# Wait placement on the sync queue for the second- and third-convolution input loads (`load2`, `load3`)

A Trainium2 kernel in raw Bass, reviewed for correctness before it was run.

## The reference

~~~python
import numpy as np
import jax
import jax.numpy as jnp
def _softmax(x, axis=-1):
    return jax.nn.softmax(x, axis=axis)
def _gelu(x):
    return jax.nn.gelu(x, approximate=True)
def _silu(x):
    return jax.nn.silu(x)
def _sigmoid(x):
    return jax.nn.sigmoid(x)
def _layernorm(x, axis=-1, eps=1e-5):
    m = jnp.mean(x, axis=axis, keepdims=True)
    v = jnp.var(x, axis=axis, keepdims=True)
    return (x - m) / jnp.sqrt(v + eps)
def _scatter_add(tgt, idx, src, axis=0):
    return tgt.at[idx].add(src)
def _segment_sum(src, seg, n):
    return jax.ops.segment_sum(src, seg, n)
kernel_name = 'mk_conv_preact_d4_conv_nchw16_449c52'
def setup_inputs(seed: int = 0):
    np.random.seed(seed)
    _w = jnp.asarray
    def _rec_inputs():
        import jax
        import jax.numpy as jnp
        _gk = jax.random.key(seed)
        x = -0.000125 + 0.9999 * jax.random.normal(jax.random.fold_in(_gk, 1), (8, 16, 512, 512), jnp.float32)
        return x
    x = _rec_inputs()
    def _L0_conv_setup():
        import jax, jax.numpy as jnp
        import numpy as np
        from jax import lax
        K = 3
        P = 1
        _CONV_PAD = K - 1 - P
        def _rconv(a, w):
            return lax.conv_general_dilated(a, w, window_strides=(1, 1), padding=[(_CONV_PAD, _CONV_PAD), (_CONV_PAD, _CONV_PAD)], dimension_numbers=('NCHW', 'OIHW', 'NCHW'))
        key = jax.random.key(seed)
        k1, k2, k3, k4, k5 = jax.random.split(key, 5)
        N, C_IN, C_OUT, H, W = (8, 16, 16, 512, 512)
        x = jax.random.normal(k1, (N, C_IN, H, W), dtype=jnp.float32)
        scale = 1.0 / np.sqrt(C_IN * K * K)
        w_real = jax.random.normal(k2, (C_IN, C_OUT, K, K), dtype=jnp.float32) * scale
        w_imag = jax.random.normal(k3, (C_IN, C_OUT, K, K), dtype=jnp.float32) * scale
        b_real = jax.random.normal(k4, (C_OUT,), dtype=jnp.float32) * scale
        b_imag = jax.random.normal(k5, (C_OUT,), dtype=jnp.float32) * scale
        return {'x': x, 'w_real': w_real, 'w_imag': w_imag, 'b_real': b_real, 'b_imag': b_imag}
    _L0_conv_all = _L0_conv_setup()
    _L0_conv_in = {k: v for k, v in _L0_conv_all.items() if k in ('w_real', 'w_imag', 'b_real', 'b_imag', )}
    del _L0_conv_all
    def _L1_conv_setup():
        import jax, jax.numpy as jnp
        import numpy as np
        key = jax.random.key(seed)
        uvs = jax.random.normal(key, (16, 16, 512, 256), dtype=jnp.float32)
        return {'uvs': uvs}
    _L1_conv_all = _L1_conv_setup()
    _L1_conv_in = {k: v for k, v in _L1_conv_all.items() if k in ()}
    del _L1_conv_all
    def _L2_conv_setup():
        import jax, jax.numpy as jnp
        import numpy as np
        B, CIN, COUT, H, W_ = (8, 16, 16, 1024, 1024)
        KH = KW = 3
        PH = PW = 1
        key = jax.random.key(seed)
        kx, kw = jax.random.split(key)
        x = jax.random.normal(kx, (B, CIN, H, W_), dtype=jnp.float32)
        Wt = jax.random.normal(kw, (COUT, CIN, KH, KW), dtype=jnp.float32) * 0.1
        return {'x': x, 'W': Wt}
    _L2_conv_all = _L2_conv_setup()
    _L2_conv_in = {k: v for k, v in _L2_conv_all.items() if k in ('W', )}
    del _L2_conv_all
    def _L3_conv_setup():
        import jax, jax.numpy as jnp
        import numpy as np
        from jax import lax
        C_OUT, C_IN, KH, KW = (16, 16, 3, 3)
        STRIDE = (1, 1)
        PADDING = ((1, 1), (1, 1))
        DILATION = (1, 1)
        key = jax.random.key(seed)
        kx, kw = jax.random.split(key)
        x = jax.random.normal(kx, (8, C_IN, 512, 512), dtype=jnp.float32)
        weight = jax.random.normal(kw, (C_OUT, C_IN * KH * KW), dtype=jnp.float32) * 0.1
        return {'x': x, 'weight': weight}
    _L3_conv_all = _L3_conv_setup()
    _L3_conv_in = {k: v for k, v in _L3_conv_all.items() if k in ('weight', )}
    del _L3_conv_all
    return {
        "x": x,
        "L0_conv_w_real": _L0_conv_in["w_real"],
        "L0_conv_w_imag": _L0_conv_in["w_imag"],
        "L0_conv_b_real": _L0_conv_in["b_real"],
        "L0_conv_b_imag": _L0_conv_in["b_imag"],
        "L2_conv_W": _L2_conv_in["W"],
        "L3_conv_weight": _L3_conv_in["weight"],
    }
def reference(x, L0_conv_w_real, L0_conv_w_imag, L0_conv_b_real, L0_conv_b_imag, L2_conv_W, L3_conv_weight):
    import jax
    import jax.numpy as jnp
    def _L0_conv_ref(x, w_real, w_imag, b_real, b_imag):
        import jax, jax.numpy as jnp
        import numpy as np
        from jax import lax
        K = 3
        P = 1
        _CONV_PAD = K - 1 - P
        def _rconv(a, w):
            return lax.conv_general_dilated(a, w, window_strides=(1, 1), padding=[(_CONV_PAD, _CONV_PAD), (_CONV_PAD, _CONV_PAD)], dimension_numbers=('NCHW', 'OIHW', 'NCHW'))
        X = jnp.fft.rfftn(x, axes=(-2, -1), norm='backward')
        Xr, Xi = (jnp.real(X), jnp.imag(X))
        wr = jnp.transpose(jnp.flip(w_real, axis=(-2, -1)), (1, 0, 2, 3))
        wi = jnp.transpose(jnp.flip(w_imag, axis=(-2, -1)), (1, 0, 2, 3))
        Yr = _rconv(Xr, wr) - _rconv(Xi, wi) + b_real[:, None, None]
        Yi = _rconv(Xr, wi) + _rconv(Xi, wr) + b_imag[:, None, None]
        Y = lax.complex(Yr, Yi)
        return jnp.fft.irfftn(Y, axes=(-2, -1), norm='backward')
    def _L1_conv_ref(uvs):
        import jax, jax.numpy as jnp
        import numpy as np
        u, v = jnp.split(uvs, 2, axis=1)
        left_gate = jax.nn.relu(jnp.sign(jnp.einsum('bkmd,bkd->bkm', u, v.sum(axis=2))))[..., None]
        right_gate = jax.nn.relu(jnp.sign(jnp.einsum('bknd,bkd->bkn', v, u.sum(axis=2))))[..., None]
        return jnp.concatenate([left_gate * u, right_gate * v], axis=1)
    def _L2_conv_ref(x, W):
        import jax, jax.numpy as jnp
        import numpy as np
        B, CIN, COUT, H, W_ = (8, 16, 16, 1024, 1024)
        KH = KW = 3
        PH = PW = 1
        return jax.lax.conv_general_dilated(x, W, window_strides=(1, 1), padding=((PH, PH), (PW, PW)), dimension_numbers=('NCHW', 'OIHW', 'NCHW'))
    def _L3_conv_ref(x, weight):
        import jax, jax.numpy as jnp
        import numpy as np
        from jax import lax
        C_OUT, C_IN, KH, KW = (16, 16, 3, 3)
        STRIDE = (1, 1)
        PADDING = ((1, 1), (1, 1))
        DILATION = (1, 1)
        w = weight.reshape(C_OUT, C_IN, KH, KW)
        out = lax.conv_general_dilated(x, w, window_strides=STRIDE, padding=PADDING, rhs_dilation=DILATION, dimension_numbers=('NCHW', 'OIHW', 'NCHW'), feature_group_count=1)
        return out
    def _gn(v, G=8, eps=1e-5):
        B_, C_, H_, W_ = v.shape
        g = v.reshape(B_, G, C_ // G, H_, W_)
        m = jnp.mean(g, axis=(2, 3, 4), keepdims=True)
        s = jnp.var(g, axis=(2, 3, 4), keepdims=True)
        return ((g - m) / jnp.sqrt(s + eps)).reshape(v.shape)
    def _ln_c(v, eps=1e-6):
        m = jnp.mean(v, axis=1, keepdims=True)
        s = jnp.var(v, axis=1, keepdims=True)
        return (v - m) / jnp.sqrt(s + eps)
    def _ln_t(v, eps=1e-5):
        m = jnp.mean(v, axis=-1, keepdims=True)
        s = jnp.var(v, axis=-1, keepdims=True)
        return (v - m) / jnp.sqrt(s + eps)
    def _to_tokens(v):
        B_, C_, H_, W_ = v.shape
        return v.reshape(B_, C_, H_ * W_).transpose(0, 2, 1)
    def _from_tokens(t, like):
        B_, C_, H_, W_ = like.shape
        return t.transpose(0, 2, 1).reshape(B_, C_, H_, W_)
    x = x + _L0_conv_ref(_gn(x), L0_conv_w_real, L0_conv_w_imag, L0_conv_b_real, L0_conv_b_imag)
    x = x + _L1_conv_ref(_gn(x))
    x = x + _L2_conv_ref(_gn(x), L2_conv_W)
    x = x + _L3_conv_ref(_gn(x), L3_conv_weight)
    return x
_drawn_inputs = setup_inputs
def setup_inputs(seed=0):
    import zlib
    import numpy as np
    out = dict(_drawn_inputs(seed))
    spreads = {}
    factors = {'L0_conv_b_real': 200.0, 'L0_conv_b_imag': 200.0}
    for name, (base, spread) in spreads.items():
        noise = np.random.default_rng([zlib.crc32(name.encode()), seed]).standard_normal(out[name].shape)
        drawn = base * np.exp(spread * noise) if base else spread * noise
        out[name] = jnp.asarray(drawn.astype(out[name].dtype))
    for name, factor in factors.items():
        out[name] = (out[name] * factor).astype(out[name].dtype)
    return out
~~~

## The kernel before

This version passed the check below.

Parts that the change does not touch are left out, as marked.

~~~python
from contextlib import ExitStack
import numpy as np
import concourse.bass as bass
from concourse import mybir
F32 = mybir.dt.float32
ALU = mybir.AluOpType
ACT = mybir.ActivationFunctionType
AX_X = mybir.AxisListType.X
B, C, N = 8, 16, 512
P = 128
HP = P // 2
ROWS = 8
STRIPS = N // ROWS
UNROLL = 4
TILES = 4
TM = P // TILES
EPS = 1e-5
HALF = N // 2
NG = 24
HW_ = HALF + NG
AHEAD = 5 * UNROLL
COUTS = 4
STORES = 16 * STRIPS // COUTS
PAIRS = STRIPS // 2
GROUP = 4
GROUPS = STRIPS // GROUP
LOADS = 12 * 16
RING = 8 * TILES * (HALF + 2)
DOT_CREDIT = 2
DOTS, DVE_DOTS = 8, 5
OTHERS = DOTS - DVE_DOTS
FREE = 1
MIXED_CREDIT = STRIPS + UNROLL
CONV_CREDIT = 3 * UNROLL + 1
PAIR_CREDIT = 5
A_CREDIT = 4
ZERO_ROW = 96
AXB, AXC, AXS = 0, 1, 2
ZR = 96
def conv_in(r, c, q):
    return HP * q + C * r + c
def tables():
# ... lines 43 to 58 left out
    for k in range(4):
        rows = split[k * P:(k + 1) * P]
        cols = n[1::2] if k < 2 else n[::2]
        hil_t[:, k, :HALF] = hil[rows][:, cols]
        hil_t[:, k, HALF:] = g[rows]
# ... lines 64 to 107 left out
    bias_rows[64:64 + C, 0] = (split == 0)
    bias_rows[64:64 + C, 1] = -hil[0][split]
    f = lambda a: np.ascontiguousarray(a, dtype=np.float32)
    return {
        "t_eye": f(np.eye(P)), "t_hil": f(hil_t), "t_fix": f(mean_fix), "t_trig": f(trig_cols),
        "t_strip": f(strip), "t_gsel": f(gsel), "t_zsel": f(zsel), "t_fold": f(fold), "t_partner": f(partner),
        "t_eye_mix": f(eye_mix), "t_eye_conv": f(eye_conv), "t_small": f(small), "t_bias": f(bias_rows),
    }
def placed(w_real, w_imag, b_real, b_imag, w2, w3):
    w = np.stack([w_real, w_imag])[:, :, :, ::-1, ::-1]
    w = w.transpose(1, 3, 4, 0, 2)
    mix = np.zeros((P, 3, 3, 2, HP), np.float32)
    uw = np.zeros((ZR, 3, 3, 2, C), np.float32)
    for c in range(C):
        for half in range(2):
            for r in range(4):
                mix[HP * half + C * r + c, :, :, :, C * r:C * r + C] = w[c]
        for k in range(3):
            uw[32 * k + c] = w[c]
    bias = np.zeros((P, 2), np.float32)
    bias[64:64 + C, 0] = b_real
    bias[64:64 + C, 1] = b_imag
    taps = (((1, 0),), ((0, 1), (1, 2)), ((0, 0), (1, 1)), ((0, 2),))
    convs = np.zeros((P, 2, 4, TM), np.float32)
    for l, wt in enumerate((w2, w3.reshape(C, C, 3, 3))):
        for m, pairs in enumerate(taps):
            for q, kw in pairs:
                for r in range(2):
                    for kh in range(3):
                        for c in range(C):
                            convs[conv_in(r + kh, c, q), l, m, C * r:C * r + C] = wt[:, c, kh, kw]
    return {"w_mix": mix, "w_u": uw, "w_bias": bias, "w_conv": convs}
class Steps:
    def __init__(self, eng, sem, base):
        self.eng, self.sem, self.base, self.n = eng, sem, base, 0
    def did(self, ins):
        ins.then_inc(self.sem, 1)
        self.n += 1
    def settle(self):
        self.eng.wait_ge(self.sem, self.base + self.n)
    def then(self, ins):
        self.did(ins)
        self.settle()
DVE_B = 15
MOMENTS = 5
Z_STEPS = 31
DVE_PREPS = 47
def program(nc, x, t_eye, t_hil, t_fix, t_trig, t_strip, t_gsel, t_zsel, t_fold, t_partner, t_eye_mix,
            t_eye_conv, t_small, t_bias, w_mix, w_u, w_bias, w_conv, out):
    with ExitStack() as ctx:
        def sb(name, *shape):
            return ctx.enter_context(nc.sbuf_tensor(name, list(shape), F32))
        def sem(name):
            return ctx.enter_context(nc.semaphore(name))
        in3 = nc.dram_tensor("in3", [2, ROWS, C, STRIPS + 2, HALF], F32).ap()
        ps = ctx.enter_context(nc.psum_tensor("ps", [P, 8, 512], F32))
        BU = (0, 1, 7)
        BT, BH, BP, BE, BZ = 0, 1, 3, 6, 7
        stat = ps[:, BE, 16:32]
        eye = sb("eye", P, P)
        hil = sb("hil", P, 4, HW_)
        fix = sb("fix", P, NG)
        trig = sb("trig", P, 2, N)
        gsel = sb("gsel", P, 128 + 128 + ZR + 128)
        fold = sb("fold", P, ZR)
        zz = sb("zz", P, N)
        zsel = sb("zsel", ZR, P + ZR)
        partner = sb("partner", P, P)
        small = sb("small", P, 1)
        bias_w = sb("bias_w", P, 2)
        mix_base = sb("mix_base", P, 3, 2, 3, HP)
        mix_s = sb("mix_s", P, 3, 2, 3, HP)
        eye_mix = sb("eye_mix", P, 2, 3, HP)
        u_base = sb("u_base", ZR, 6, 48)
        conv_w = sb("conv_w", P, 2, 4, TM)
        conv_eye = sb("conv_eye", P, 2, 4, TM)
        conv_s = sb("conv_s", P, 4, TM)
        x1f = sb("x1", P, STRIPS * N)
        x1 = x1f[:].rearrange("p (q s w) -> p q s w", q=2, s=STRIPS)
        xin = sb("xin", P, UNROLL, N)
        cout = xin
        pair_out = xin[:].rearrange("p k w -> p (k w)").rearrange("p (b q k w) -> p b q k w", b=2, q=2, k=2)
        shared = sb("shared", P, RING)
        cin = shared[:, 0:2 * TILES * GROUP * HALF].rearrange("p (e t k w) -> p e t k w", e=2, t=TILES, k=GROUP)
        taken = 0
        def part(pattern, **dims):
            nonlocal taken
            size = int(np.prod(list(dims.values())))
            taken += size
            assert taken <= RING
            return shared[:, taken - size:taken].rearrange(pattern, **dims)
        stack = part("p (b g w) -> p b g w", b=2, g=2, w=N)
        xa = part("p (k w) -> p k w", k=UNROLL, w=N)
        xt = part("p (a b) -> p a b", a=4, b=P)
        product = shared[:, 0:OTHERS * N].rearrange("p (b w) -> p b w", b=OTHERS)
        junk = part("p (q w) -> p (q w)", q=2, w=HALF)
        wst = part("p (o g a m) -> p o g a m", o=2, g=2, a=3, m=HP)
        strip = part("p (k w) -> p k w", k=UNROLL, w=P + 4 + HP)
        vy = sb("vy", P, N)[:]
        zt = sb("zt", P, 4, ZR)[:]
        acc = sb("acc", P, N)[:]
        gp = sb("gp", P, 2, NG)
        gt = sb("gt", P, NG)
        gst = sb("gst", P, 2, 2, 12)
        ev_e = sb("ev_e", P, 2, 6)
        work = sb("work", P, 2, N)
        vc, vs = (work[:, k, :] for k in range(2))
        colv = vs
        u = sb("u", P, N)
        cols = sb("cols", P, 8, STRIPS)
        vec = sb("vec", P, 32)
        red = sb("red", P, DOTS)
        s_const = sem("constants_loaded")
        s_setup = sem("setup_steps")
        s_based = sem("setup_done")
        s_pool = sem("pool_zeroed")
        a_loaded = [sem(f"a_loaded{k}") for k in range(UNROLL)]
        a_table = [sem(f"a_table{k}") for k in range(UNROLL)]
        a_squared, a_projected = sem("a_squared"), sem("a_projected")
        z_steps = sem("z_steps")
        v_xsq = sem("x_squares")
        d_prep, v_var, a_root = sem("dve_prep_steps"), sem("var_ready"), sem("root_ready")
        a_kept, p_zt = sem("column_sums_kept"), sem("pe_zt")
        p_stat, p_zin, p_zh, p_u = sem("pe_stat"), sem("pe_zin"), sem("pe_zh"), sem("pe_u")
        v_sums0, v_zt, v_scaled, v_z, v_u = sem("sums0"), sem("zt_ready"), sem("mix_scaled"), sem("z_ready"), sem("u_ready")
        x_loaded = [sem(f"x_loaded{k}") for k in range(UNROLL)]
        turned, xt_ready, h_done, h_ready = sem("turned"), sem("xt_ready"), sem("h_done"), sem("h_ready")
        g_taken, g_ready, w_ready, e_done = sem("g_taken"), sem("g_ready"), sem("w_ready"), sem("e_done")
        pc_done, ps_done, mixed = sem("pc_done"), sem("ps_done"), sem("mixed")
        b_steps, y_done, y_squared, y_added = sem("b_steps"), sem("y_done"), sem("y_squared"), sem("y_added")
        acc_zero = sem("acc_zeroed")
        v_sums1, p_stat1, v_colv = sem("sums1"), sem("pe_stat1"), sem("colv_ready")
        dotted, dots_kept = sem("dotted"), sem("dots_kept")
        multiplied, a_dotted = sem("multiplied"), sem("dotted_by_act")
        v_sums2, p_stat2, v_conv2 = sem("sums2"), sem("pe_stat2"), sem("conv2_weights")
        gated, v_gates = sem("gated"), sem("gates_ready")
        c_stored = [sem(f"c_stored{h}") for h in range(COUTS // 2)]
        c_loaded = [sem(f"conv_group_loaded{e}") for e in range(2)]
        d_top, d_bottom = sem("row_above_loaded"), sem("row_below_loaded")
        edged = sem("edge_columns_fixed")
        v_pad3, pad3_stored = sem("pad3_ready"), sem("pad_rows3_stored")
        convolved, evicted, c_squared, c_reduced = sem("convolved"), sem("evicted"), sem("c_squared"), sem("c_reduced")
        v_sums3, p_stat3, v_conv3, p_bias3, v_bias3 = sem("sums3"), sem("pe_stat3"), sem("conv3_weights"), sem("pe_bias3"), sem("bias3")
        block = ctx.enter_context(nc.Block())
        MEAN, RS, NEGM, VAR, MZ, MEANP, SV, BIAS3, EDGE = 0, 1, 2, 3, 5, 6, 7, 9, 10
        ST, ST1, CM, XSQ, ZSUM, ZV = 12, 14, 16, 17, 18, 20
        def v1(k, p0=0, p1=P):
            return vec[p0:p1, k:k + 1]
        assert STRIPS % UNROLL == 0 and UNROLL == GROUP == COUTS
        G_OUT, G_CIN, G_Z, G_PART = (0, 128), (128, 256), (256, 256 + ZR), (256 + ZR, 384 + ZR)
        split_in = lambda a: a.rearrange("p (w q) -> p q w", q=2)
        halves = lambda a: a.rearrange("p (q w) -> p q w", q=2)
        def strip_of(s):
            return x1[:, :, bass.ds(s, 1), :].rearrange("p q a w -> p q (a w)")
        def in_groups(eng, group):
            group(0, 0, 0)
            with eng.Fori(0, (GROUPS - 2) // 2) as jj:
                group(jj * 2 + 1, 1, jj)
                group(jj * 2 + 2, 0, jj + 1)
            group(GROUPS - 1, 1, GROUPS // 2 - 1)
        @block.sync
        def _(sp):
            for dst, src in ((eye[:], t_eye), (hil[:], t_hil), (fix[:], t_fix), (trig[:], t_trig),
                             (gsel[:], t_gsel), (zsel[:], t_zsel), (fold[:], t_fold), (conv_w[:], w_conv), (conv_eye[:], t_eye_conv), (partner[:], t_partner),
                             (small[:], t_small), (bias_w[:], w_bias), (eye_mix[:], t_eye_mix),
                             (x1f[:, 0:1152], w_mix.rearrange("p a b c d -> p (a b c d)")),
                             (x1f[0:ZR, 1536:1824], w_u.rearrange("p a b c d -> p (a b c d)")),
                             (x1f[:, 2048:3072].rearrange("p (a b) -> p a b", a=2), t_bias)):
                sp.dma_start(dst, src).then_inc(s_const, 16)
            def load_x(i, s, slot, dst, loaded):
                for g in range(2):
                    src = x[i].rearrange("c (s g r) w -> s g r c w", g=2, r=4)[s, g]
                    sp.dma_start(dst[HP * (1 - g):HP * (2 - g), slot, :], src).then_inc(loaded[slot], 16)
            for h in range(COUTS // 2):
                sp.sem_inc(c_stored[h], FREE)
            def load_next(image, s, t, k):
                sp.wait_ge(a_squared, t + 1)
                sp.wait_ge(a_projected, t + 1)
                sp.dma_start(xa[:, k, :], x[image].rearrange("c (s r) w -> s r c w", r=ROWS)[s]).then_inc(a_loaded[k], 16)
            with sp.Fori(0, STRIPS // UNROLL) as j:
                for k in range(UNROLL):
                    s = j * UNROLL + k
                    load_next(0, s, s, k)
                    sp.dma_start(strip[:, k, :], t_strip[s]).then_inc(a_table[k], 16)
            def image(i, more):
                with sp.Fori(0, STRIPS // UNROLL) as j:
                    for k in range(UNROLL):
                        s = j * UNROLL + k
                        t = i * STRIPS + s
                        sp.wait_ge(c_stored[k // 2], i * (3 * STORES) + FREE)
                        sp.wait_ge(a_projected, t + STRIPS + 1 if more else B * STRIPS + A_CREDIT)
                        sp.wait_ge(mixed, t + 1 - UNROLL + MIXED_CREDIT)
                        load_x(i, s, k, xin, x_loaded)
                        sp.wait_ge(convolved, i * (2 * PAIRS) + PAIR_CREDIT)
                        sp.dma_start(strip[:, k, :], t_strip[s]).then_inc(x_loaded[k], 16)
                        if more:
                            load_next(i + 1, s, t + STRIPS, k)
                pieces = ((1, 0, 4, C, 0), (2, 0, 4, 3 * C, 0), (0, 1, 3, 0, 0), (3, 0, 3, 5 * C, 0), (0, 0, 1, P - C, -1), (3, 3, 1, 0, 1))
                def load2(g, e, use):
                    top, bottom = (type(g) is int and g == 0), (type(g) is int and g == GROUPS - 1)
                    sp.wait_ge(convolved, i * (2 * PAIRS) + g * 2 - 2 + PAIR_CREDIT)
                    sp.wait_ge(gated, i * STRIPS + (STRIPS if bottom else g * GROUP + GROUP + 1))
                    for at_end, slot, t, r, done in ((top, 0, 0, 0, d_top), (bottom, GROUP - 1, 3, 3, d_bottom)):
                        if at_end:
                            for q in range(2):
                                d0 = HP * q + C * r
                                sp.dma_start(cin[d0:d0 + C, e, t, slot, :], u[ZERO_ROW:ZERO_ROW + C, HALF * q:HALF * (q + 1)]).then_inc(done, 16)
                    for t, r, rows, p0, shift in pieces:
                        first = 1 if top and shift < 0 else 0
                        count = GROUP - first - (1 if bottom and shift > 0 else 0)
                        for q in range(2):
                            d0 = HP * q + C * r
                            sp.dma_start(cin[d0:d0 + C * rows, e, t, first:first + count, :],
                                         x1[p0:p0 + C * rows, q, bass.ds(g * GROUP + shift + first, count), :]).then_inc(c_loaded[e], 16)
                in_groups(sp, load2)
                sp.wait_ge(v_pad3, i + 1)
                for h in range(COUTS // 2):
                    sp.wait_ge(c_stored[h], i * (3 * STORES) + STORES + FREE)
                for r8, s8 in ((ROWS - 1, 0), (0, STRIPS + 1)):
                    sp.dma_start(in3[:, r8, :, s8, :].rearrange("q c w -> c q w"), halves(vc[0:C, :])).then_inc(pad3_stored, 16)
                sp.wait_ge(pad3_stored, (i + 1) * 32)
                def load3(g, e):
                    sp.wait_ge(convolved, i * (2 * PAIRS) + PAIRS + g * 2 - 2 + PAIR_CREDIT)
                    for t, r, rows, p0, shift in pieces:
                        for q in range(2):
                            d0, r8 = HP * q + C * r, p0 // C
                            sp.dma_start(cin[d0:d0 + C * rows, e, t, :, :].rearrange("p k w -> p (k w)"),
                                         in3[q, r8:r8 + rows, :, bass.ds(g * GROUP + shift + 1, GROUP), :].rearrange("r c k w -> (r c) (k w)")).then_inc(c_loaded[e], 16)
                with sp.Fori(0, GROUPS // 2) as j:
                    for e in range(2):
                        load3(j * 2 + e, e)
            with sp.Fori(0, B - 1) as i:
                image(i, True)
            image(B - 1, False)
            for h in range(COUTS // 2):
                sp.wait_ge(c_stored[h], B * (3 * STORES) + FREE)
        @block.gpsimd
        def _(pool):
            pool.sem_inc(y_added, FREE)
            nc.gpsimd.memset(u[:], 0.0).then_inc(s_pool, 1)
            nc.gpsimd.memset(u_base[:], 0.0).then_inc(s_pool, 1)
            with pool.Fori(0, B) as i:
                with pool.Fori(0, STRIPS) as s:
                    t = i * STRIPS + s
                    pool.wait_ge(acc_zero, i + 1)
                    pool.wait_ge(y_done, t + 1 + FREE)
                    pool.wait_ge(y_added, t + FREE)
                    nc.gpsimd.tensor_tensor(halves(acc), halves(acc), strip_of(s), ALU.add).then_inc(y_added, 1)
                with pool.Fori(0, STRIPS // DOTS) as j:
                    for b in range(OTHERS):
                        n = (i * (STRIPS // DOTS) + j) * OTHERS + b
                        pool.wait_ge(v_colv, i + 1)
                        pool.wait_ge(a_dotted, n + 1)
                        nc.gpsimd.tensor_tensor(halves(product[:, b, :]), strip_of(j * DOTS + DVE_DOTS + b),
                                                halves(colv), ALU.mult).then_inc(multiplied, 1)
                with pool.Fori(0, STRIPS // COUTS) as j:
                    for o in range(COUTS):
                        pool.wait_ge(v_bias3, i + 1)
                        pool.wait_ge(evicted, (i * 2 + 1) * STRIPS + j * COUTS + o + 1 + CONV_CREDIT)
                        ends = cout[:, o, 0:N:N - 1]
                        nc.gpsimd.tensor_tensor(ends, ends, vec[:, EDGE:EDGE + 2], ALU.add).then_inc(edged, 1)
        @block.scalar
        def _(act):
            act.sem_inc(a_squared, A_CREDIT)
            act.sem_inc(a_dotted, OTHERS)
            act.sem_inc(evicted, CONV_CREDIT)
            for signal in (y_squared, xt_ready, h_ready):
                act.sem_inc(signal, FREE)
            def square_next(s, t, loads, k):
                act.wait_ge(a_loaded[k], loads * 16)
                nc.scalar.activation(junk, xa[:, k, :], ACT.Square, accum_out=cols[:, 6, bass.ds(s, 1)]).then_inc(a_squared, 1)
            with act.Fori(0, STRIPS // UNROLL) as j:
                for k in range(UNROLL):
                    act.wait_ge(a_squared, j * UNROLL + k + A_CREDIT)
                    square_next(j * UNROLL + k, j * UNROLL + k, j + 1, k)
            def keep(n):
                act.wait_ge(a_projected, n * STRIPS + STRIPS + A_CREDIT)
                nc.scalar.activation(halves(zz[:]), split_in(ps[:, BZ, :]), ACT.Identity).then_inc(a_kept, 1)
            keep(0)
            def root(i, n, dst, p1=P):
                act.wait_ge(v_var, i * MOMENTS + n + 1)
                nc.scalar.activation(v1(dst + 1, 0, p1), v1(dst + 3, 0, p1), ACT.Sqrt).then_inc(a_root, 1)
            root(0, 0, 0)
            root(0, 1, ZV, ZR)
            def image(i, more):
                act.wait_ge(v_scaled, i + 1)
                def bring(t, loads, k):
                    act.wait_ge(x_loaded[k], loads * 48)
                    act.wait_ge(mixed, t - 1 + MIXED_CREDIT)
                    b = k % 2
                    nc.scalar.activation(halves(stack[0:HP, b, 0, :]), split_in(xin[HP:P, k, :]), ACT.Identity,
                                         bias=v1(NEGM, HP, P))
                    nc.scalar.activation(halves(stack[HP:P, b, 1, :]), split_in(xin[0:HP, k, :]), ACT.Identity,
                                         bias=v1(NEGM, 0, HP))
                    act.wait_ge(turned, t + 1)
                    act.wait_ge(h_done, t + FREE)
                    nc.scalar.activation(xt.rearrange("p a b -> p (a b)"), ps[:, BT, :], ACT.Identity).then_inc(xt_ready, 1)
                    act.wait_ge(h_done, t + 1 + FREE)
                    act.wait_ge(g_ready, t + FREE)
                    nc.scalar.activation(gp[:], ps[:, BH:BH + 2, HALF:HW_], ACT.Identity).then_inc(g_taken, 1)
                    nc.scalar.activation(halves(stack[HP:P, b, 0, :]), ps[HP:P, BH:BH + 2, 0:HALF], ACT.Identity).then_inc(h_ready, 1)
                    nc.scalar.activation(halves(stack[0:HP, b, 1, :]), ps[0:HP, BH:BH + 2, 0:HALF], ACT.Identity).then_inc(h_ready, 1)
                def square(t, s):
                    act.wait_ge(y_done, t + 1 + FREE)
                    act.wait_ge(y_squared, t + FREE)
                    act.wait_ge(a_squared, t + STRIPS + A_CREDIT if more else B * STRIPS + A_CREDIT)
                    nc.scalar.activation(halves(junk), strip_of(s), ACT.Square,
                                         accum_out=cols[:, 1, bass.ds(s, 1)]).then_inc(y_squared, 1)
                u0 = i * (STRIPS // UNROLL)
                t0 = i * STRIPS
                bring(t0, u0 + 1, 0)
                with act.Fori(0, STRIPS // UNROLL - 1) as j:
                    for k in range(UNROLL):
                        s = j * UNROLL + k
                        bring(t0 + s + 1, u0 + j + 1 + (k + 1) // UNROLL, (k + 1) % UNROLL)
                        square(t0 + s, s)
                        if more:
                            act.wait_ge(y_squared, t0 + s + 1 + FREE)
                            square_next(s, t0 + STRIPS + s, u0 + STRIPS // UNROLL + j + 1, k)
                for s in range(STRIPS - UNROLL, STRIPS):
                    if s + 1 < STRIPS:
                        bring(t0 + s + 1, u0 + s // UNROLL + 1, (s + 1) % UNROLL)
                    square(t0 + s, s)
                    if more:
                        act.wait_ge(y_squared, t0 + s + 1 + FREE)
                        square_next(s, t0 + STRIPS + s, u0 + STRIPS // UNROLL + s // UNROLL + 1, s % UNROLL)
                if more:
                    keep(i + 1)
                act.wait_ge(y_squared, t0 + STRIPS + FREE)
                if more:
                    act.wait_ge(a_squared, t0 + 2 * STRIPS + A_CREDIT)
                root(i, 2, 0)
                with act.Fori(0, STRIPS // DOTS) as j:
                    for b in range(OTHERS):
                        n = (i * (STRIPS // DOTS) + j) * OTHERS + b
                        act.wait_ge(multiplied, n + 1)
                        act.wait_ge(a_dotted, n + OTHERS)
                        nc.scalar.activation(junk, product[:, b, :], ACT.Identity,
                                             accum_out=cols[:, 2, bass.ds(j * DOTS + DVE_DOTS + b, 1)]).then_inc(a_dotted, 1)
                root(i, 3, ZV)
                for ph in range(2):
                    if ph == 1:
                        root(i, 4, ZV)
                    act.wait_ge(v_gates if ph == 0 else v_bias3, i + 1)
                    if ph == 0:
                        def gate(s):
                            xs = strip_of(s)
                            nc.scalar.activation(xs, xs, ACT.Identity, scale=cols[:, 4, bass.ds(s, 1)],
                                                 bias=cols[:, 5, bass.ds(s, 1)]).then_inc(gated, 1)
                        for k in range(AHEAD):
                            gate(k)
                    def evict2(j, more):
                        for b in range(2):
                            for kk in range(2):
                                s = j * UNROLL + 2 * b + kk
                                if more:
                                    gate(s + AHEAD)
                                act.wait_ge(convolved, i * (2 * PAIRS) + j * 2 + b + 1 + PAIR_CREDIT)
                                act.wait_ge(c_stored[b], i * (3 * STORES) + j * 16 + FREE)
                                act.wait_ge(c_squared, i * STRIPS + s + 1 - COUTS + CONV_CREDIT)
                                nc.scalar.activation(pair_out[:, b, :, kk, :], ps[:, 2 + 2 * b:4 + 2 * b, HALF * kk:HALF * (kk + 1)], ACT.Identity,
                                                     bias=v1(MEANP), accum_out=cols[:, 2, bass.ds(s, 1)]).then_inc(evicted, 1)
                            act.wait_ge(evicted, i * (2 * STRIPS) + j * UNROLL + 2 * b + 2 + CONV_CREDIT)
                            act.dma_start(in3[:, :, :, bass.ds(j * UNROLL + 2 * b + 1, 2), :].rearrange("q r c k w -> (r c) q (k w)"),
                                          pair_out[:, b].rearrange("p q k w -> p q (k w)")).then_inc(c_stored[b], 16)
                    def evict3(j):
                        for b in range(2):
                            for kk in range(2):
                                o = 2 * b + kk
                                act.wait_ge(convolved, (i * 2 + 1) * PAIRS + j * 2 + b + 1 + PAIR_CREDIT)
                                act.wait_ge(c_stored[b], i * (3 * STORES) + STORES + j * 32 + FREE)
                                nc.scalar.activation(cout[:, o, :].rearrange("p (w q) -> p q w", q=2), ps[:, 2 + 2 * b:4 + 2 * b, HALF * kk:HALF * (kk + 1)],
                                                     ACT.Identity, bias=v1(BIAS3)).then_inc(evicted, 1)
                            for kk in range(2):
                                o = 2 * b + kk
                                act.wait_ge(edged, i * STRIPS + j * UNROLL + o + 1)
                                act.dma_start(out[i].rearrange("c (s r) w -> s r c w", r=ROWS)[j * UNROLL + o], cout[:, o, :]).then_inc(c_stored[b], 16)
                    def evict(j, more):
                        if ph == 0:
                            evict2(j, more)
                        else:
                            evict3(j)
                    ahead = AHEAD // UNROLL if ph == 0 else 0
                    first = 0
                    if ph == 1 and more:
                        first = 10
                        with act.Fori(0, first) as j:
                            evict(j, False)
                        root(i + 1, 0, 0)
                        root(i + 1, 1, ZV, ZR)
                    with act.Fori(first, STRIPS // UNROLL - ahead) as j:
                        evict(j, ph == 0)
                    for j in range(STRIPS // UNROLL - ahead, STRIPS // UNROLL):
                        evict(j, False)
            with act.Fori(0, B - 1) as i:
                image(i, True)
            image(B - 1, False)
        @block.vector
        def _(dve):
            V = nc.vector
            dve.sem_inc(c_squared, CONV_CREDIT)
            dve.sem_inc(dotted, DOT_CREDIT)
            for signal in (g_ready, y_done, dots_kept, c_reduced):
                dve.sem_inc(signal, FREE)
            st = Steps(dve, s_setup, 0)
            dve.wait_ge(s_const, 16 * 16)
            dve.wait_ge(s_pool, 2)
            wm = x1f[:, 0:1152].rearrange("p (a b c d) -> p a b c d", a=3, b=3, c=2)
            wu = x1f[0:ZR, 1536:1824].rearrange("p (a b c d) -> p a b c d", a=3, b=3, c=2)
            tmp = x1f[:, 4096:8192]
            q3 = tmp[:, 0:1152].rearrange("p (j b c d) -> p j b c d", j=3, b=3, c=2)
            pm = tmp[:, 1152:1152 + 768].rearrange("p (j f c d) -> p j f c d", j=3, f=2, c=2)
            fl = lambda a: a.rearrange("p b c d -> p (b c d)")
            st.did(V.tensor_copy(fl(q3[:, 0]), fl(wm[:, 1])))
            st.did(V.tensor_tensor(fl(q3[:, 1]), fl(wm[:, 2]), fl(wm[:, 0]), ALU.add))
            st.then(V.tensor_tensor(fl(q3[:, 2]), fl(wm[:, 2]), fl(wm[:, 0]), ALU.subtract))
            for j in range(3):
                for f, op in enumerate((ALU.add, ALU.subtract)):
                    st.did(V.tensor_tensor(pm[:, j, f], q3[:, j, 2], q3[:, j, 0], op))
            st.settle()
            for j in range(3):
                re, im = ((1, 0), (1, 1)) if j < 2 else ((1, 1), (-1, 0))
                for g in range(2):
                    for kind in range(2):
                        h0 = HP * (g ^ kind)
                        sl = slice(h0, h0 + HP)
                        for a in range(3):
                            which, sgn = ((re, 1), (im, -1)) [kind] if a != AXC else ((im, 1), (re, 1))[kind]
                            src = q3[sl, j, 1, which[1]] if a == AXS else pm[sl, j, a, which[1]]
                            st.did(V.tensor_scalar(mix_base[sl, j, g, a, :], src, float(which[0] * sgn), None, ALU.mult))
            pu = tmp[0:ZR, 2048:2048 + 192].rearrange("p (k f c d) -> p k f c d", k=3, f=2, c=2)
# ... lines 539 to 542 left out
            for z, blk, d1, re, im in ((0, 0, 2, (1, 0), (1, 1)), (0, 1, 2, (1, 1), (-1, 0)),
                                       (1, 2, 0, (1, 0), (1, 1)), (2, 2, 0, (-1, 1), (1, 0))):
                sl = slice(32 * z, 32 * z + C)
                for k, (which, sgn, f) in enumerate(((re, 1, 0), (im, -1, 0), (im, 1, 1), (re, 1, 1), (re, 1, 2), (im, -1, 2))):
                    src = wu[sl, d1, 1, which[1]] if f == 2 else pu[sl, d1, f, which[1]]
                    st.did(V.tensor_scalar(u_base[sl, k, 16 * blk:16 * blk + 16], src, float(-which[0] * sgn), None, ALU.mult))
            sl = slice(64, 64 + C)
# ... lines 550 to 575 left out
            def prepare(n):
# ... lines 577 to 590 left out
                zs, zhs, zg = vc, vs, gt
                if type(n) is not int:
                    dve.wait_ge(pad3_stored, n * 32)
                c.did(V.tensor_scalar(zs[0:ZR, :], ps[0:ZR, BT, :], v1(MZ, 0, ZR), v1(ZV + 1, 0, ZR), ALU.subtract, ALU.mult))
                dve.wait_ge(p_zh, n + 1)
# ... lines 596 to 760 left out
        def _(pe):
            pe.sem_inc(a_projected, A_CREDIT)
            pe.sem_inc(mixed, MIXED_CREDIT)
            pe.sem_inc(convolved, PAIR_CREDIT)
            pe.sem_inc(h_done, FREE)
            pe.wait_ge(s_const, 16 * 16)
# ... lines 767 to 785 left out
            def prepare_z(n):
                pe.wait_ge(a_kept, n + 1)
                if type(n) is not int:
                    pe.wait_ge(v_bias3, n)
                for k in range(4):
# ... lines 791 to 818 left out
            def image(i, more):
# ... lines 820 to 884 left out
                def conv_pair(n, b, strips_in):
# ... lines 886 to 891 left out
                    for kk in range(2):
                        for t in range(TILES):
# ... lines 894 to 896 left out
                            mm = pe.matmul(ps[TM * t:TM * (t + 1), 3 + 2 * b, w0:w0 + HALF - 1], conv_s[0:HP, 3, :],
                                           strips_in[0:HP, t, kk, 1:HALF], start=False, stop=True, skip_group_check=True)
                    mm.then_inc(convolved, 1)
                def conv2_group(g, e, use):
                    pe.wait_ge(v_conv2, i + 1)
# ... lines 902 to 905 left out
                    for b in range(2):
                        conv_pair(i * (2 * PAIRS) + g * 2 + b, b, cin[:, e, :, 2 * b:2 * b + 2, :])
                in_groups(pe, conv2_group)
                pe.wait_ge(v_sums3, i * 2 + 2)
# ... lines 910 to 919 left out
                for upto, also in ((4, prepare_z), (8, prepare_h), (12, prepare_u), (STRIPS // UNROLL, None)):
                    with pe.Fori(done // 2, upto // 2) as j:
                        for e in range(2):
                            pe.wait_ge(c_loaded[e], (i * GROUPS + GROUPS // 2 + j + 1) * LOADS)
                            for b in range(2):
                                conv_pair((i * 2 + 1) * PAIRS + (j * 2 + e) * 2 + b, b, cin[:, e, :, 2 * b:2 * b + 2, :])
                    done = upto
                    if also and more:
# ... lines 928 to 931 left out
def kernel(x, L0_conv_w_real, L0_conv_w_imag, L0_conv_b_real, L0_conv_b_imag, L2_conv_W, L3_conv_weight):
# ... lines 933 to 941 left out
    args = {n: nc.dram_tensor(n, v.shape, _mybir.dt.from_np(v.dtype), kind="ExternalInput").ap() for n, v in arrays.items()}
    args["out"] = nc.dram_tensor("out", (B, C, N, N), _mybir.dt.float32, kind="ExternalOutput").ap()
# ... lines 944 to 947 left out
~~~

## The change

The change trims and reorders the waits in front of the convolution loads on the sync queue. The zero rows above and below the image come from `u` and do not depend on the gating pass, so their DMAs are issued before the `gated` wait to hide their latency. The first group drops its `convolved` wait, because the strip loop has already waited for the previous image's convolutions. The wait on the stored pad rows moves into `load3`, next to the loads that need it.

~~~diff
--- before.py
+++ after.py
@@ -304,15 +304,16 @@
                             load_next(i + 1, s, t + STRIPS, k)
                 pieces = ((1, 0, 4, C, 0), (2, 0, 4, 3 * C, 0), (0, 1, 3, 0, 0), (3, 0, 3, 5 * C, 0), (0, 0, 1, P - C, -1), (3, 3, 1, 0, 1))
                 def load2(g, e, use):
                     top, bottom = (type(g) is int and g == 0), (type(g) is int and g == GROUPS - 1)
-                    sp.wait_ge(convolved, i * (2 * PAIRS) + g * 2 - 2 + PAIR_CREDIT)
-                    sp.wait_ge(gated, i * STRIPS + (STRIPS if bottom else g * GROUP + GROUP + 1))
+                    if not top:
+                        sp.wait_ge(convolved, i * (2 * PAIRS) + g * 2 - 2 + PAIR_CREDIT)
                     for at_end, slot, t, r, done in ((top, 0, 0, 0, d_top), (bottom, GROUP - 1, 3, 3, d_bottom)):
                         if at_end:
                             for q in range(2):
                                 d0 = HP * q + C * r
                                 sp.dma_start(cin[d0:d0 + C, e, t, slot, :], u[ZERO_ROW:ZERO_ROW + C, HALF * q:HALF * (q + 1)]).then_inc(done, 16)
+                    sp.wait_ge(gated, i * STRIPS + (STRIPS if bottom else g * GROUP + GROUP + 1))
                     for t, r, rows, p0, shift in pieces:
                         first = 1 if top and shift < 0 else 0
                         count = GROUP - first - (1 if bottom and shift > 0 else 0)
                         for q in range(2):
@@ -324,10 +325,10 @@
                 for h in range(COUTS // 2):
                     sp.wait_ge(c_stored[h], i * (3 * STORES) + STORES + FREE)
                 for r8, s8 in ((ROWS - 1, 0), (0, STRIPS + 1)):
                     sp.dma_start(in3[:, r8, :, s8, :].rearrange("q c w -> c q w"), halves(vc[0:C, :])).then_inc(pad3_stored, 16)
-                sp.wait_ge(pad3_stored, (i + 1) * 32)
                 def load3(g, e):
+                    sp.wait_ge(pad3_stored, (i + 1) * 32)
                     sp.wait_ge(convolved, i * (2 * PAIRS) + PAIRS + g * 2 - 2 + PAIR_CREDIT)
                     for t, r, rows, p0, shift in pieces:
                         for q in range(2):
                             d0, r8 = HP * q + C * r, p0 // C
~~~

## The check

The check is the build for the chip, then a run in the instruction-level simulator with its race detector on. The run must end, and the outputs must be finite and agree with the reference within bounds. The ways it can end:

A. it passes
B. a data race: two accesses to the same memory (SBUF, PSUM or DRAM) that nothing orders, a PSUM bank conflict among them
C. a semaphore race: a wait that different increments can meet, or an increment or clear that is not ordered with a wait and can change what the wait sees
D. deadlock or hang: instructions wait on each other for ever, whether the build finds the cycle, the simulator stops, or the run times out
E. NaN or inf turns up in an output or on the way
F. wrong values: finite, but they differ from the reference by more than the check allows
G. a read of memory that was never written or still holds another tile's data, or an access out of bounds
H. the build refuses the kernel: no space, an operand or instruction that the hardware rules do not allow, or a check of the builder such as low-precision accumulation
I. the chip stops the program with an error

## The review, before the run

**Dropped `convolved` wait for g = 0.** The old bound was i·64 − 2 + 5 = i·64 + 3. The strip loop of the same image already executed `sp.wait_ge(convolved, i * (2 * PAIRS) + PAIR_CREDIT)`, which is i·64 + 5, earlier on the same queue. The previous image's reads of `cin` are therefore finished, and dropping the wait is safe.

**`pad3_stored` wait inside `load3`.** The two pad DMAs per image add 32, and the bound (i + 1)·32 does not change. The wait still precedes the first load of `in3`, and later trips only repeat a satisfied wait. This is safe.

**Bottom zero row (g = 15, e = 1).** It still follows the `convolved` wait for i·64 + 33. With the credit of 5, that means 28 pairs of this image are done, so group 13 has left the e = 1 slot. Those pairs depend on gated data, so stages A, B and the dots are over. This is safe.

**Zero source.** `u` from row 96 up is cleared by the Pool memset. DVE waits on `s_pool` before its setup, and the PE's mixing, which SP waits on, comes after that. No shown line writes those rows later.

**Top zero row (g = 0, e = 0).** This place deserves the least trust. The destination is `cin[d0:d0 + C, 0, 0, 0, :]` with d0 = 0 and 64, which is `shared` columns 0 to 255 on partitions 0–15 and 64–79.

`cin` is not private memory. It is a view of `shared[:, 0:8192]`. The first `part(...)` is `stack`, at columns 0 to 2047, so `stack[:, 0, 0, :]` is columns 0 to 511. `product` is `shared[:, 0:OTHERS * N]`, so its slot b = 0 is also columns 0 to 511. Both cover the zero row's bytes.

Before the change, `gated >= i*64 + 5` kept this DMA away from them. ACT issues `gate` only after `v_gates`, which follows the mixing and the dots. With that wait moved below the DMA and the `convolved` wait skipped, the only guards are what the strip loop already waited for.

Take image 0, last strip, t = 63:
- `mixed >= 63 + 1 - 4 + 68 = 128`. From a start of 68, this proves that strips 0–59 are mixed.
- `load_next` waits `a_squared >= 128`. With the credit of 4, this is 124 squares, or next-image strips 0–59. In ACT order that puts `bring` of strip 60 behind, but not 61 to 63.

SP then issues the zero row. ACT's `bring` for strip 62 uses b = 0. It waits on `x_loaded[2]` and on `mixed >= 61 + 68 = 129`, then writes `stack[0:HP, 0, 0, :]` and later `stack[HP:P, 0, 0, :]`. Both writes hit the zero row's bytes. No wait orders either one against the DMA. The PE's use of the strip 60 and 62 stacks is equally unordered.

Later, Pool writes `product[:, 0, :]` after `v_colv` and `a_dotted`, and ACT reads it in the dots. Neither waits for `d_top`. The Trainium skill's architecture overview says that engines run independently and that unsynchronised access to the same memory is a real hazard.

In value terms, the zeros may corrupt a strip operand. More likely, strip 62 or `product` overwrites them, and conv2's top padding row then holds leftover products. The output would be finite but wrong. The race detector should stop on the overlapping DMA and engine accesses first, already in image 0.

**Deadlock and semaphore counts.** No increment was removed or added. `d_top` and `d_bottom` still get two increments of 16 per image. Issuing earlier cannot block anything. Shapes, dtypes and PSUM use are unchanged.

Chances: A 3%, B 91%, C 1%, D 1%, E 0.5%, F 3%, G 0.5%, H 0%, I 0%.

Forecast: B

## The result

The version failed with a data race.

~~~text
RaceCondition: Single-core race (core 0)
WRITE(shared) without proper synchronization with prior op READ(shared) which is PE instruction #1313, but this WRITE is only synchronized with PE instructions through #1299. The current op is SDMA packets on HWDGE queue of SP (qSPDynamicHW) engines 0,1,2,3,4,5,6,7,8,9,10,11,12,13,14,15 (#400 on engine 0).
Prior Instruction I-5468 :  PE Matmult out=[dt.float32@ps_set+2560:[[4096, 64], [1, 512]]] in=[dt.float32@shared_set:[[8256, 128], [1, 512]], dt.float32@shared_set+5248:[[8256, 128], [1, 64]]] start_tensor_calc=False stop_tensor_calc=True tile_size=(128, 64) tile_position=(0, 0) 
Current Instruction I-297 :  SP DMACopy out=[dt.float32@shared_set:[[8256, 16], [1, 256]]] in=[dt.float32@u_set+49152:[[512, 16], [1, 256]]] queue=qSPDynamicHW mode=Copy oob_is_err=True cce_op=AluOpType.bypass single_packet=False ant_dge_precooked=False  update:S[row_above_loaded]+=16
~~~

## The repair

A later version passed the same check. Against the failing version:

~~~diff
--- before.py
+++ after.py
@@ -299,26 +299,29 @@
                         sp.wait_ge(mixed, t + 1 - UNROLL + MIXED_CREDIT)
                         load_x(i, s, k, xin, x_loaded)
                         sp.wait_ge(convolved, i * (2 * PAIRS) + PAIR_CREDIT)
                         sp.dma_start(strip[:, k, :], t_strip[s]).then_inc(x_loaded[k], 16)
                         if more:
                             load_next(i + 1, s, t + STRIPS, k)
                 pieces = ((1, 0, 4, C, 0), (2, 0, 4, 3 * C, 0), (0, 1, 3, 0, 0), (3, 0, 3, 5 * C, 0), (0, 0, 1, P - C, -1), (3, 3, 1, 0, 1))
                 def load2(g, e, use):
                     top, bottom = (type(g) is int and g == 0), (type(g) is int and g == GROUPS - 1)
-                    if not top:
+                    if top:
+                        sp.wait_ge(gated, i * STRIPS + GROUP + 1)
+                    else:
                         sp.wait_ge(convolved, i * (2 * PAIRS) + g * 2 - 2 + PAIR_CREDIT)
                     for at_end, slot, t, r, done in ((top, 0, 0, 0, d_top), (bottom, GROUP - 1, 3, 3, d_bottom)):
                         if at_end:
                             for q in range(2):
                                 d0 = HP * q + C * r
                                 sp.dma_start(cin[d0:d0 + C, e, t, slot, :], u[ZERO_ROW:ZERO_ROW + C, HALF * q:HALF * (q + 1)]).then_inc(done, 16)
-                    sp.wait_ge(gated, i * STRIPS + (STRIPS if bottom else g * GROUP + GROUP + 1))
+                    if not top:
+                        sp.wait_ge(gated, i * STRIPS + (STRIPS if bottom else g * GROUP + GROUP + 1))
                     for t, r, rows, p0, shift in pieces:
                         first = 1 if top and shift < 0 else 0
                         count = GROUP - first - (1 if bottom and shift > 0 else 0)
                         for q in range(2):
                             d0 = HP * q + C * r
                             sp.dma_start(cin[d0:d0 + C * rows, e, t, first:first + count, :],
                                          x1[p0:p0 + C * rows, q, bass.ds(g * GROUP + shift + first, count), :]).then_inc(c_loaded[e], 16)
                 in_groups(sp, load2)
                 sp.wait_ge(v_pad3, i + 1)
~~~

## Which parts matter

Each of these was run through the same check:

- only the part of the repair at lines 308 to 308 (from `if not top:`) of the failing version: passed the check
- only the part of the repair at lines 315 to 315 (from `sp.wait_ge(gated, i * STRIPS + (STRIPS if bottom else g * GROUP + GROU`) of the failing version: failed with a data race, as before

## Why

**The fault.** `load2` for g = 0 now issues the top zero row before `sp.wait_ge(gated, ...)`. In the version that passed, that wait stood above the DMA, with bound i·64 + 5 for the top group.

The destination `cin[d0:d0 + C, e, t, slot, :]` with e = t = slot = 0 is columns 0–255 of `shared`, on partitions 0–15 and 64–79. `cin` is only a view of `shared`. The first `part(...)` of the same tensor is `stack`, so `stack[:, 0, 0, :]` is columns 0–511. `product[:, 0, :]` covers the same columns.

**Reading the message.** The current operation writes `shared_set:[[8256, 16], [1, 256]]`, which is 16 partitions by 256 columns from offset 0. Its source is `u_set+49152`, or 96 · 512, which is `ZERO_ROW`. It raises `row_above_loaded`, the name of `d_top`. So it is the first of the two top zero-row DMAs.

The prior operation is a matmul that reads `shared_set:[[8256, 128], [1, 512]]`, which is `stack[:, 0, 0, :]`. Its other operand starts at 5248. Adding the parts up, `stack` 2048, `xa` 2048, `xt` 512 and `junk` 512 put `wst` at 5120, so 5248 is `wst[:, 0, 0, AXS, :]`. This is a mixing matmul of an even strip, which SP does not know to be complete.

**Why SP is not ordered behind it.** With the `gated` wait moved below the DMA and the `convolved` wait skipped for `top`, the nearest waits left above it are the strip loop's.
- For image 0 at t = 63, the `mixed` bound is 63 + 1 − 4 + 68 = 128. Against the starting credit of 68 that is 60 increments, which leaves the last four strips open.
- The loop's `convolved` wait, i·64 + 5, covers the previous image's reads of `cin`. It says nothing about this image's use of `stack`.

This fits "only synchronized with PE instructions through #1299" while #1313 reads the bytes. The PE's mixing code is left out, so #1313 is not tied to a strip here.

**The repair.** The part at line 308 turns `if not top:` into an `if top:` branch with `sp.wait_ge(gated, i * STRIPS + GROUP + 1)`, and keeps the `convolved` wait under `else`. That part alone passed. It restores the old bound, since g·GROUP + GROUP + 1 is 5 at g = 0, ahead of the zero row.

This is a cure. ACT issues `gate` only after it waits on `v_gates`, and after its own `y_squared` wait for all 64 strips and its `a_dotted` instructions. The zeros therefore land once `stack` and `product` are finished with, taking DVE's `y_done`, whose code is left out, to follow the mixing; the passing run agrees.

The part at line 315 alone failed with a data race as before. It makes the `gated` wait below the zero-row DMAs conditional; alone, it leaves the top group with no `gated` wait at all. With the line-308 part in place, that second wait is a repeat for the top group, so skipping it has nothing to do with the race.

Neither repair restores the `convolved` wait for the top group or moves the `pad3_stored` wait back. Those two edits are harmless to this check.

**Not settled.** The message names no image, but its count fits image 0: by the printed code SP issues 16 + 128 + 256 = 400 DMAs before image 0's first zero row, which is #400 when counted from 0. It names one pair only. The ACT writes of `stack` and the Pool writes of `product` over the same bytes are unordered by the printed code, but no tool line shows them.

## On a chip

It would do harm on a chip: the engines run independently (the Trainium skill's "Trainium Architecture — The Big Picture"), so the zeros can land in a mixing operand that is still in use. Worse, by the code, Pool's later write of `product[:, 0, :]` covers the zero row and no later DMA of the first group writes that row again. The second convolution's top padding would then hold products, unless the DMA landed very late; this was not run on a chip.

## The review in hindsight

The review was right in letter and cause. The deciding step was to resolve the view to columns: "`cin` is not private memory. It is a view of `shared[:, 0:8192]`", set beside `stack` and `product` at the same columns. It then asked what SP had already waited for, and the count `mixed >= 128` left strips 60 to 63 open.

It put the ACT writes of strip 62 first and mentioned the PE's reads in one sentence: "The PE's use of the strip 60 and 62 stacks is equally unordered." The tool stopped on a PE read of the b = 0 stack, so that sentence was the one that came true. Its "already in image 0" fits the message's #400, the number of DMAs that SP issues before image 0's first zero row.

Its value estimate could have been firmer. Pool writes all of `product[:, 0, :]` after the last strip, so the zeros are overwritten unless the DMA lands very late.

Its findings that the dropped `convolved` wait and the moved `pad3_stored` wait are safe agree with the passing repair, which keeps both edits.

## What to carry to other kernels

When a wait is moved below a DMA, check what it protected on the destination side as well as on the source side. Here the source zeros needed no further wait, but the destination bytes still belonged to an earlier stage. Where several views share one tensor, work out the column range of each view and list every user of those bytes. Then count which waits left above the DMA cover the last trips of the earlier loop, because a wait such as SP's on `mixed`, with `- UNROLL` in its bound, trails by several strips.
